# A change to a kernel

A Trainium2 kernel in raw Bass. Each change is traced through the code before it is run; then its result is given, and at the end why.

## The inputs

From the reference program:

~~~python
kernel_name = 'mk_gnn_ffn_d2_gnn_r8_2711c7'
~~~

The reference program's inputs, by name, type and shape:

~~~text
x: float32 [12500, 256]
src: int32 [212500]
dst: int32 [212500]
L0_gnn_W: float32 [256, 256]
L0_gnn_att_src: float32 [4, 64]
L0_gnn_att_dst: float32 [4, 64]
L0_gnn_bias: float32 [256]
L0_ffn_Wr: float32 [256, 8]
L0_ffn_br: float32 [8]
L0_ffn_W1: float32 [8, 256, 256]
L0_ffn_b1: float32 [8, 256]
L0_ffn_g1: float32 [8, 256]
L0_ffn_be1: float32 [8, 256]
L0_ffn_m1: float32 [8, 256]
L0_ffn_v1: float32 [8, 256]
L0_ffn_W2: float32 [8, 256, 256]
L0_ffn_b2: float32 [8, 256]
L0_ffn_g2: float32 [8, 256]
L0_ffn_be2: float32 [8, 256]
L0_ffn_m2: float32 [8, 256]
L0_ffn_v2: float32 [8, 256]
L0_ffn_Wo: float32 [8, 256, 256]
L0_ffn_bo: float32 [8, 256]
L1_gnn_W: float32 [256, 256]
L1_gnn_att_src: float32 [8, 32]
L1_gnn_att_dst: float32 [8, 32]
L1_gnn_bias: float32 [256]
L1_gnn_gamma: float32 [256]
L1_gnn_beta: float32 [256]
L1_ffn_W_gat: float32 [256, 16]
L1_ffn_att_src: float32 [4, 4]
L1_ffn_att_dst: float32 [4, 4]
L1_ffn_b_gat: float32 [16]
L1_ffn_ln_gamma: float32 [16]
L1_ffn_ln_beta: float32 [16]
L1_ffn_W1: float32 [4, 256, 512]
L1_ffn_b1: float32 [4, 512]
L1_ffn_W2: float32 [4, 512, 256]
L1_ffn_b2: float32 [4, 256]
L1_ffn_edge_index: int32 [2, 131072]
~~~

## The kernel

This version passes the check below. Parts that the changes do not touch are left out, as marked.

~~~python
from contextlib import ExitStack
import concourse.bass as bass
from concourse import mybir
ALU = mybir.AluOpType
ACT = mybir.ActivationFunctionType
AX = mybir.AxisListType
F32 = mybir.dt.float32
I32 = mybir.dt.int32
P = 128
NODES, DIM = 12500, 256
NB = -(-NODES // P)
CHUNK = 4
# ... lines 13 to 28 left out
LOT = 4
HELD = 21
SPAN = 32
class Ctx:
# ... lines 33 to 47 left out
    def sem(self, name):
        self.sems.append(self.nc.alloc_semaphore(f"{self.stage}_{name}"))
        return self.sems[-1]
class Link:
    def __init__(self, eng, sem, base=0):
        self.eng, self.sem, self.base, self.n = eng, sem, base, 0
    def on(self, eng):
        self.eng = eng
        return self
    def __call__(self, ins):
        self.n += 1
        ins.then_inc(self.sem, 1)
        self.eng.wait_ge(self.sem, self.base + self.n)
def make_constants(nc, c):
# ... lines 62 to 66 left out
    filled, shaped = c.sem("filled"), c.sem("shaped")
# ... lines 68 to 84 left out
def sort_keys(nc, K, name, src, dst, keys, tag, own, tables):
    M = keys[0].shape[1]
    LB, PB = M.bit_length() - 1, P.bit_length() - 1
    E = src.shape[0]
# ... lines 89 to 98 left out
    with Ctx(nc, name) as c:
# ... lines 100 to 104 left out
        assert tables.SLOTS == PB and tables.LOT == 8
        loaded, numbered, made, stepped, turned, moved = (
            c.sem(n) for n in ("loaded", "numbered", "made", "stepped", "turned", "moved"))
# ... lines 108 to 115 left out
        with nc.Block() as block:
            @block.sync
            def _(sp):
                for ap, t in ((src, srci), (dst, dsti)):
# ... lines 120 to 130 left out
            def _(dve):
# ... lines 132 to 179 left out
                for j in range(1, PB + 1):
                    if j < PB:
                        tables.count(dve, j, 0)
                    for q in range(Q):
                        dve.wait_ge(turned, (j - 1) * 2 * Q + q + 1)
                        (keep, turn), (o_keep, o_turn) = flips(j, across[q][:, :, :]), flips(
                            j, columns(keys[1 - now], q))
                        nc.vector.tensor_copy(o_keep, keep).then_inc(moved, 1)
                        ts(o_turn, turn, -1.0, None, ALU.mult).then_inc(moved, 1)
# ... lines 189 to 226 left out
class FirstTables:
    SLOTS, LOT, STORES = 7, 8, 4
    def __init__(self, nc, K, name, xin, ws, table, ready):
# ... lines 230 to 232 left out
        self.pairs = [range(s * self.LOT, min(s * self.LOT + self.LOT, self.N)) for s in range(self.SLOTS)]
        assert self.pairs[-1].stop == self.N and len(self.pairs[-1]) > 0
        self.done = [p.stop for p in self.pairs]
    def place(self, c):
        L, C = self.LOT, self.ws.shape[2]
# ... lines 238 to 246 left out
        self.x_in = [c.sem(f"x_in{s}") for s in range(2 * L)]
        self.stored = [c.sem(f"stored{s}") for s in range(self.STORES)]
        (self.counted, self.var_ready, self.sd_ready, self.inverted, self.scaled, self.xn_ready, self.xT_ready,
         self.xT_copied, self.h_ready, self.h_copied) = (c.sem(n) for n in (
# ... lines 251 to 266 left out
    def count(self, dve, slot, half):
        nc, mv = self.nc, self.mv[slot % 2]
        pairs = self.pairs[slot][half * self.LOT // 2:(half + 1) * self.LOT // 2]
        for n in pairs:
            dve.wait_ge(self.x_in[n % len(self.x)], 16 * (n // len(self.x) + 1))
            for j in range(2):
                m = nc.vector.bn_stats(self.stats[:, (n % self.LOT) * 2 + j, :], self.x[n % len(self.x)][:, j, :])
        if pairs:
            m.then_inc(self.counted, 1)
            dve.wait_ge(self.counted, sum(len(self.pairs[s]) > h * self.LOT // 2
                                          for s in range(slot + 1) for h in range(2) if (s, h) <= (slot, half)))
            for n in pairs:
                for j in range(2):
                    m = nc.vector.bn_aggr(mv[:, (n % self.LOT) * 2 + j, :], self.stats[:, (n % self.LOT) * 2 + j, :])
# ... lines 281 to 291 left out
    def even(self, act):
# ... lines 293 to 298 left out
        def norm(slot):
# ... lines 300 to 303 left out
            for n in self.pairs[slot]:
                for j in range(2):
                    q = (n % self.LOT) * 2 + j
                    m = nc.scalar.activation(self.xn[n % self.LOT][:, j, :], self.x[n % len(self.x)][:, j, :],
# ... lines 308 to 334 left out
    def multiply(self, pe, slot):
        nc, pairs = self.nc, self.pairs[slot]
        def turn(n):
# ... lines 338 to 340 left out
            for k in range(KC):
                for j in range(2):
                    mm = nc.tensor.transpose(self.xTp[n % 2][:, k, j, :], self.xn[n % self.LOT][:, j, k * P:(k + 1) * P],
# ... lines 344 to 354 left out
        for n in pairs[0:2]:
            turn(n)
        for n in pairs:
            rows(n)
            if n + 2 in pairs:
                turn(n + 2)
class RouterOrder:
    SLOTS, LOCAL, SEP, PIECES = 6, 4, 32, 7
    def __init__(self, nc, K, c, name, src, dst, sorted_keys, seps, firsts, start, count):
        self.nc, self.K, self.src, self.dst, self.start, self.count = nc, K, src, dst, start, count
        self.sorted_keys, self.seps, self.firsts = sorted_keys, seps, firsts
        self.words = sorted_keys.rearrange("(w o) -> w o", o=1)
        E = src.shape[0]
# ... lines 368 to 385 left out
        (self.loaded, self.numbered, self.made, self.stepped, self.turn_ready, self.turned, self.moved, self.emptied,
         self.settled, self.kept, self.firsts_in, self.row_ready, self.seps_in, self.word_ready, self.words_in,
         self.ended, self.start_in) = (c.sem(name + n) for n in (
             "loaded", "numbered", "made", "stepped", "turn_ready", "turned", "moved", "emptied", "settled", "kept",
             "firsts_in", "row_ready", "seps_in", "word_ready", "words_in", "ended", "start_in"))
    def load(self, sp):
        for ap, t in ((self.src, self.srci), (self.dst, self.dsti)):
# ... lines 393 to 411 left out
    def fetch_seps(self, pool, half):
# ... lines 413 to 415 left out
        for b in range(half * NB // 2, (half + 1) * NB // 2):
            self.nc.gpsimd.indirect_dma_start(self.near[:, b, :], None, self.seps,
                                              bass.IndirectOffsetOnAxis(ap=self.rowi[:, b:b + 1], axis=0))\
                .then_inc(self.seps_in, 16)
    def fetch_words(self, pool, half):
        if half == 0:
            pool.wait_ge(self.word_ready, 1)
        for b in range(half * NB // 2, (half + 1) * NB // 2):
            self.nc.gpsimd.indirect_dma_start(self.near[:, b, :].bitcast(I32), None, self.words,
                                              bass.IndirectOffsetOnAxis(ap=self.wordi[:, b:b + 1], axis=0))\
                .then_inc(self.words_in, 16)
    def turn(self, pe, banks, count):
# ... lines 428 to 433 left out
    def vector(self, dve, banks):
# ... lines 435 to 491 left out
        for j in range(1, self.PB + 1):
            now = j % 2
            for q, bank in enumerate(banks):
                dve.wait_ge(turned, turns + q + 1)
                (keep, turn), (o_keep, o_turn) = flips(j, bank[:, :, :]), flips(j, columns(keys[now], q))
                nc.vector.tensor_copy(o_keep, keep).then_inc(moved, 1)
                ts(o_turn, turn, -1.0, None, ALU.mult).then_inc(moved, 1)
# ... lines 499 to 562 left out
        for _ in range(self.SLOTS - 2):
# ... lines 564 to 576 left out
class EdgeSums:
    G, LAG = 42, 1
    def __init__(self, nc, K, c, cols, H, F, table, sorted_keys, start, count, nodes, made, fill, rsum, endi, has):
# ... lines 580 to 588 left out
        self.src = c.sb("resrc", [P, cols], I32)
# ... lines 590 to 599 left out
        self.rows_in = [c.sem(f"rerows_in{j}") for j in range(2)]
        (self.loaded, self.numbered, self.moved, self.ready, self.began_in, self.ad_in, self.piece, self.diff_ready,
         self.exp_ready, self.piece_done, self.kept) = (c.sem("re" + n) for n in (
# ... lines 603 to 618 left out
    def split_keys(self, dve):
        nc, cols, has, first, tmpn = self.nc, self.cols, self.has, self.first, self.tmpn
        dst, dstf, inner, before = self.dst, self.dstf, self.lone, self.run
# ... lines 622 to 626 left out
        link(ts(self.src[:, :], dst[:, 1:cols + 1], NODE_MASK, None, ALU.bitwise_and))
# ... lines 628 to 651 left out
    LOTS, AHEAD = 8, 4
    def fetch(self, pool, outputs):
# ... lines 654 to 656 left out
        nc.gpsimd.indirect_dma_start(self.began[:, :], None, self.table,
                                     bass.IndirectOffsetOnAxis(ap=self.head0[:, 0:1], axis=0)).then_inc(self.began_in, 16)
        for g in range(self.NG + 1):
# ... lines 660 to 662 left out
            lots = [col + n * j // self.LOTS for j in range(self.LOTS)]
            for u in range(col, col + n):
                if u in lots:
                    now = g * self.LOTS + lots.index(u) - self.AHEAD
                    if now > 0:
                        pool.wait_ge(outputs, now)
                nc.gpsimd.indirect_dma_start(self.rows[:, u, :], None, self.table,
                                             bass.IndirectOffsetOnAxis(ap=self.src[:, u:u + 1], axis=0))\
                    .then_inc(self.rows_in[g % 2], 16)
    def load(self, sp, g, col, n):
        if g > 0:
            sp.wait_ge(self.diff_ready, g)
        sp.dma_start(self.ad[:, 0:n, :], self.fill.rearrange("(p c) w -> p c w", p=P)[:, bass.ds(col, n), :])\
          .then_inc(self.ad_in, 16)
    def store(self, sp, g, col, n):
        sp.wait_ge(self.piece_done, g + 1)
        sp.dma_start(self.rsum.rearrange("(p c) w -> p c w", p=P)[:, bass.ds(col, n), :],
                     self.rows[:, bass.ds(col, n), :]).then_inc(self.kept, 16)
# ... lines 681 to 684 left out
    def highs(self, dve, g, col, n, landed):
# ... lines 686 to 689 left out
        first, inner, low = self.first[:, bass.ds(col, n)], self.inner[:, 0:n], self.low[:, 0:n]
        high = lambda a, b: self.rows[:, bass.ds(col + a, b - a), W:X]
# ... lines 692 to 699 left out
        dve.wait_ge(*landed)
        link(tt(score, self.rows[:, bass.ds(col, n), 0:H], ad, ALU.add))
# ... lines 702 to 713 left out
    def sums(self, dve, g, col, n):
# ... lines 715 to 717 left out
        rows = lambda a, b, c, d: self.rows[:, bass.ds(col + a, b - a), c:d]
# ... lines 719 to 730 left out
    def finish(self):
        nc, K, H, W, D, X, NG = self.nc, self.K, self.H, self.W, self.D, self.X, self.NG
        col, n = self.span(NG)
        with Ctx(nc, "rf") as c:
# ... lines 735 to 740 left out
            met, join = c.sb("met", [P, X]), c.sb("join", [P, 3, W])
            merged = c.sb("merged", [P, X])
            (ch, spread, rows_turned, step_ready, step_exp, state_ready, back, met_in, join_ready, join_exp, merge_ready,
             merge_out) = (c.sem(q) for q in (
                 "ch", "spread", "rows_turned", "step_ready", "step_exp", "state_ready", "back", "met_in", "join_ready",
                 "join_exp", "merge_ready", "merge_out"))
            with nc.Block() as block:
# ... lines 748 to 768 left out
                def _(pool):
                    pool.wait_ge(self.kept, 16 * (NG + 1))
                    nc.gpsimd.indirect_dma_start(met[:, :], None, self.rsum,
                                                 bass.IndirectOffsetOnAxis(ap=self.meeti[:, 0:1], axis=0))\
                        .then_inc(met_in, 16)
                    pool.wait_ge(merge_ready, 1)
                    nc.gpsimd.indirect_dma_start(self.rsum, bass.IndirectOffsetOnAxis(ap=self.goali[:, 0:1], axis=0),
# ... lines 776 to 819 left out
def edge_layout(nc, K, name, keys, cols, lay, lasts, arena):
    KB = cols // P
    assert keys.shape[1] == cols and KB % 4 == 0
    with Ctx(nc, name) as c:
# ... lines 824 to 832 left out
        before = c.sb("before", [P, 1])
# ... lines 834 to 839 left out
        (numbered, shifted, beside_in, src_ready, src_done, low_ready, low_done, mark_ready, reach_ready, kept, reach_in,
         head_ready, tallied, tally_ready, counted, cont_ready, scaled, turned, taken, stored, ch) = (c.sem(n) for n in (
# ... lines 842 to 848 left out
        here, there, after = nodef[:, 1:cols + 1], nodef[:, 0:cols], nodef[:, 2:cols + 2]
        with nc.Block() as block:
# ... lines 851 to 871 left out
            def _(pool):
                nc.gpsimd.iota(minus[:, :], [[0, 1]], base=-1, channel_multiplier=1).then_inc(numbered, 1)
                nc.gpsimd.iota(quadi[:, :], [[0, 1]], base=0, channel_multiplier=LOT).then_inc(numbered, 1)
# ... lines 875 to 883 left out
            def _(pe):
                def turn(g):
# ... lines 886 to 896 left out
                for g in range(len(groups) // 2):
                    turn(g)
                pe.wait_ge(mark_ready, 1)
                for g in range(len(groups) // 2, len(groups)):
                    turn(g)
# ... lines 902 to 911 left out
            def _(dve):
# ... lines 913 to 931 left out
                link(ts(work, node[:, :], P - 1, None, ALU.bitwise_and))
                dve.sem_inc(low_ready, 1)
                link(ts(pads, here, float(NB * P), -4.0 * P, ALU.is_ge, ALU.mult))
                dve.wait_ge(low_done, 1)
                link(stt(out=low, in0=low, scalar=-1.0, in1=pads, op0=ALU.mult, op1=ALU.add))
                dve.sem_inc(mark_ready, 1)
                dve.wait_ge(beside_in, 1)
                link(copy(nodef[:, 0:1], besidep[:, 0, 0:1]))
                link(copy(nodef[:, cols + 1:cols + 2], besidep[:, 0, 1:2]))
                link(nc.vector.memset(nodef[0:1, 0:1], -1.0))
                link(tt(ends[:, :, 0, :], tiled(here), tiled(there), ALU.not_equal))
                link(tt(ends[:, :, 1, :], tiled(here), tiled(after), ALU.not_equal))
                link(nc.vector.tensor_reduce(cont[:, :, :], ends[:, :, :, :], AX.X, ALU.max))
                link(ts(cont[:, :, :], cont[:, :, :], LOW, None, ALU.mult))
                dve.sem_inc(cont_ready, 1)
                for g in range(len(groups) // 2):
                    take(g)
                link(ts(headi[:, 0, :], tiled(node[:, :])[:, :, 0], P - 1, None, ALU.bitwise_and))
                link(ts(headi[:, 1, :], tiled(node[:, :])[:, :, 0], 7, None, ALU.arith_shift_right))
                link(copy(headf[:, :, :], headi[:, :, :]))
                dve.wait_ge(turned, len(groups) // 2)
                for q, t in enumerate((srcf, pads)):
                    link(tt(tiled(t), K["iota"][:, :].unsqueeze(1).to_broadcast([P, KB, P]),
                            headf[:, q, :].unsqueeze(2).to_broadcast([P, KB, P]), ALU.is_equal))
                dve.sem_inc(head_ready, 1)
                dve.wait_ge(numbered, 2)
                link(copy(before[:, :], minus[:, :]))
                link(ts(upto[:, :], K["iota"][:, :], before[:, 0:1], None, ALU.is_gt))
                for g in range(len(groups) // 2, len(groups)):
                    take(g)
                dve.wait_ge(tallied, 1)
                link(copy(tally[:, :], tallyp[:, 0, 0:NB]))
                dve.sem_inc(tally_ready, 1)
                dve.wait_ge(reach_in, 16)
                link(ts(away, reach[:, 0:cols], -1.0, before[:, 0:1], ALU.mult, ALU.add))
                link(ts(away, away, P - 1, None, ALU.bitwise_and))
                link(tt(step, reach[:, 1:cols + 1], reach[:, 0:cols], ALU.subtract))
                link(tt(side[:, :, 1], away, step, ALU.is_ge))
                dve.sem_inc(mark_ready, 1)
                dve.wait_ge(counted, 1)
                link(nc.vector.tensor_tensor_scan(tile[:, :], K["ones"][:, 0:NB], countp[:, 1, 0:NB], -1.0, ALU.mult,
                                                  ALU.add))
                link(tt(tile[:, :], tile[:, :], countp[:, 1, 0:NB], ALU.subtract))
                link(tt(tile[:, :], tile[:, :], countp[:, 0, 0:NB], ALU.add))
                link(copy(tilei[:, :], tile[:, :]))
                link(ts(rank[:, :], tilei[:, :], LOT - 1, None, ALU.bitwise_and))
                link(ts(tilei[:, :], tilei[:, :], 2, 9, ALU.arith_shift_right, ALU.logical_shift_left))
                link(tt(rank[:, :], rank[:, :], tilei[:, :], ALU.bitwise_or))
                assert LOT == 4 and P == 128
                link(tt(lasts, rank[:, :], quadi[:, 0:1].to_broadcast([P, NB]), ALU.bitwise_or))
def sum_messages(nc, K, name, tiles, H, table, lay, sums, room, beside):
    W, R, D, G, T = DIM + H, DIM + 2 * H, DIM // H, H // 4, SPAN
    N = tiles // T
    LOTS, LEAD, BANKS, RING = T // LOT, 3, 4, 4
    HEAD = T // 2
    STEPS = 19
    WC, AC = slice(DIM, DIM + H), slice(DIM, DIM + 2 * H)
    HELD = 4
    assert tiles % T == 0 and N % 2 == 1 and H % 4 == 0 and T % BANKS == 0 and LOTS % RING == 0 and LOTS % HELD == 0
    with Ctx(nc, name) as c:
        slot = [room[:, a * T * R:(a + 1) * T * R].rearrange("p (t r) -> p t r", r=R) for a in range(2)]
        now = room[:, 2 * T * R:2 * T * R + HELD * LOT * W].rearrange("p (s w) -> p s w", w=W)
        carried = c.sb("carried", [P, W])
        src = [c.sb(f"src{a}", [P, T], I32) for a in range(2)]
        side = [c.sb(f"side{a}", [P, T, 2]) for a in range(2)]
        mark, keep = ([side[a][:, :, q] for a in range(2)] for q in range(2))
        ends = [c.sb(f"ends{a}", [P, 2, P]) for a in range(2)]
        fm, lm = ([ends[a][:, q, :] for a in range(2)] for q in range(2))
        both_cont = [c.sb(f"cont{a}", [P, T, 2]) for a in range(2)]
        cont = [both_cont[a][:, :, :].rearrange("p t q -> p q t") for a in range(2)]
        to = [c.sb(f"to{q}", [P, LOT, P]) for q in range(RING)]
        inn, innt = c.sb("inn", [P, P]), c.sb("innt", [P, T])
        fill, fwd, ad, bwd = (c.sb(n, [P, G, P]) for n in ("fill", "fwd", "ad", "bwd"))
        score, low = c.sb("score", [P, 2, G, P]), c.sb("low", [P, G, P])
        tails, cin = c.sb("tails", [P, 2, G, T]), c.sb("cin", [P, 2, G, T])
        over = c.sb("over", [P, 2, G, T + 1])
        heads, cinb = c.sb("heads", [P, G, T]), c.sb("cinb", [P, G, T])
        passb = c.sb("passb", [P, G, T + 1])
        fixc = c.sb("fixc", [P, G])
        asrc = c.sb("asrc", [P, 2 * H, T])
        fix = c.sb("fix", [1, H])
        sump = [c.ps(f"sump{j}", [P, 512]) for j in range(BANKS)]
        inp, backp, firstp, fixp = (c.ps(n, [P, 512]) for n in ("inp", "backp", "firstp", "fixp"))
        src_in, meta_in, landed = ([c.sem(f"{n}{a}") for a in range(2)] for n in ("src_in", "meta_in", "landed"))
        (a_turned, d_turned, f_turned, weighed, exp_ready, fix_exp, fix_ready, fixed, corrected, msg_ready, cleared,
         scanned, picked, absolute, to_ready, summed, added, passed) = (c.sem(n) for n in (
             "a_turned", "d_turned", "f_turned", "weighed", "exp_ready", "fix_exp", "fix_ready", "fixed", "corrected",
             "msg_ready", "cleared", "scanned", "picked", "absolute", "to_ready", "summed", "added", "passed"))
        held = [c.sem(f"held{s}") for s in range(HELD)]
        METAS = 1 + P // T + 1
        with nc.Block() as block:
            @block.sync
            def _(sp):
                def load_src(a, k):
                    sp.dma_start(src[a][:, :], lay["srcs"][:, bass.ds(k * T, T)]).then_inc(src_in[a], 16)
                def load_meta(a, k):
                    sp.dma_start(side[a][:, :, :], lay["side"][:, bass.ds(k * T, T), :]).then_inc(meta_in[a], 16)
                    for q in range(P // T):
                        sp.dma_start(ends[a][q * T:(q + 1) * T, :, :].rearrange("t q e -> t (q e)"),
                                     lay["ends"][bass.ds(k * (2 * T * P), 2 * T * P)].rearrange("(t e) -> t e", e=2 * P))\
                          .then_inc(meta_in[a], 16)
                    sp.dma_start(both_cont[a][:, :, :].rearrange("p t q -> p (t q)"),
                                 lay["cont"][bass.ds(k * (2 * T), 2 * T)].partition_broadcast(P))\
                      .then_inc(meta_in[a], 16)
                def again(a, k, turn):
                    sp.wait_ge(landed[a], turn * (16 * T) + 16 * T)
                    load_src(a, k)
                    if k > 2:
                        keep_lots(k - 3, range(LOTS // 2, LOTS))
                        load_meta(1 - a, k - 1)
                    keep_lots(k - 2, range(LOTS // 2))
                def keep_lots(k, lots):
                    for q in lots:
                        sp.wait_ge(added, k * T + (q + 1) * LOT + BANKS)
                        s = q % HELD
                        sp.dma_start(sums[bass.ds((k * LOTS + q) * P, P), :],
                                     now[:, s * LOT:(s + 1) * LOT, :].rearrange("p u w -> p (u w)"))\
                          .then_inc(held[s], 16)
                for a in range(2):
                    load_src(a, a)
                    load_meta(a, a)
                if beside is not None:
                    beside(sp)
                again(0, 2, 0)
                for i in range(N // 2 - 1):
                    again(1, i * 2 + 3, i)
                    again(0, i * 2 + 4, i + 1)
                keep_lots(N - 3, range(LOTS // 2, LOTS))
                load_meta(0, N - 1)
                for k in (N - 2, N - 1):
                    keep_lots(k, range(LOTS))
                for s in range(HELD):
                    sp.wait_ge(held[s], N * LOTS // HELD * 16)
            @block.gpsimd
            def _(pool):
                def gather(a, u):
                    nc.gpsimd.indirect_dma_start(
                        slot[a][:, u, :], None, table,
                        bass.IndirectOffsetOnAxis(ap=src[a][:, u:u + 1], axis=0)).then_inc(landed[a], 16)
                def again(i, r):
# ... lines 1072 to 1077 stand in the diff
                for a in range(2):
                    pool.wait_ge(src_in[a], 16)
                    pool.sem_inc(passed, 1)
                    for u in range(T):
                        gather(a, u)
                for i in range(N // 2 - 1):
                    for r in range(2):
                        again(i, r)
                again(N // 2 - 1, 0)
            @block.scalar
            def _(act):
                def rows_to(a, k, q, turn):
                    act.wait_ge(meta_in[a], turn * (16 * METAS) + 16 * METAS)
                    act.wait_ge(summed, k * T + (q + 1) * LOT)
                    s = q % RING
                    for u in range(LOT):
                        ab = nc.scalar.activation(to[s][:, u, :], K["iota"][:, :], ACT.Abs,
                                                  bias=mark[a][:, q * LOT + u:q * LOT + u + 1])
                    ab.then_inc(absolute, 1)
                    act.wait_ge(absolute, k * LOTS + q + 1)
                    nc.scalar.activation(to[s][:, :, :], to[s][:, :, :], ACT.Relu, bias=K["ones"][:, 0:1], scale=-1.0)\
                      .then_inc(to_ready, 1)
                def weights(a, k):
                    act.wait_ge(d_turned, k + 1)
                    nc.scalar.activation(slot[a][:, :, WC], backp[:, 0:G * P].rearrange("p (h t) -> p t h", t=T),
                                         ACT.Exp).then_inc(exp_ready, 1)
                    act.wait_ge(f_turned, k + 1)
                    nc.scalar.activation(fix[0:1, :], firstp[0:1, 0:G * P].rearrange("p (h t) -> p h t", t=T)[:, :, 0],
                                         ACT.Exp).then_inc(fix_exp, 1)
                def pick(a, k, turn):
                    act.wait_ge(landed[a], turn * (16 * T) + 16 * T)
                    act.wait_ge(weighed, k * STEPS)
                    nc.scalar.copy(asrc[:, :, :], slot[a][:, :, AC].rearrange("p t h -> p h t")).then_inc(picked, 1)
                def early(a, k, turn):
                    rows_to(a, k, 0, turn)
                    weights(a, k)
                    for q in range(1, LOTS // 2 + 1):
                        rows_to(a, k, q, turn)
                def late(a, k, turn):
                    for q in range(LOTS // 2 + 1, LOTS):
                        rows_to(a, k, q, turn)
                act.sem_inc(summed, RING * LOT)
                pick(0, 0, 0)
                early(0, 0, 0)
                for i in range(N // 2 - 1):
                    pick(1, i * 2 + 1, i)
                    late(0, i * 2, i)
                    early(1, i * 2 + 1, i)
                    pick(0, i * 2 + 2, i + 1)
                    late(1, i * 2 + 1, i)
                    early(0, i * 2 + 2, i + 1)
                pick(1, N - 2, N // 2 - 1)
                late(0, N - 3, N // 2 - 1)
                early(1, N - 2, N // 2 - 1)
                late(1, N - 2, N // 2 - 1)
                pick(0, N - 1, N // 2)
                early(0, N - 1, N // 2)
                late(0, N - 1, N // 2)
            @block.tensor
            def _(pe):
                def turn_in(k):
                    pe.wait_ge(picked, k + 1)
                    for g in range(2 * G):
                        mm = nc.tensor.transpose(inp[:, g * P:(g + 1) * P],
                                                 asrc[:, 4 * g:4 * g + 4, :].rearrange("p h t -> p (h t)"),
                                                 K["ident"][:, :])
                    mm.then_inc(a_turned, 1)
                def turn_back(k):
                    pe.wait_ge(weighed, k * STEPS + 17)
                    for g in range(G):
                        mm = nc.tensor.transpose(backp[:, g * P:(g + 1) * P], low[:, g, :], K["ident"][:, :])
                    mm.then_inc(d_turned, 1)
                    pe.wait_ge(weighed, k * STEPS + 19)
                    for g in range(G):
                        mm = nc.tensor.transpose(firstp[0:1, g * P:(g + 1) * P], fixc[:, g:g + 1], K["ident"][:, :])
                    mm.then_inc(f_turned, 1)
                def correct(k):
                    pe.wait_ge(to_ready, k * LOTS + 1)
                    pe.wait_ge(fix_ready, k + 1)
                    nc.tensor.matmul(fixp[:, 0:H], to[0][0:1, 0, :], fix[0:1, :], start=True, stop=True)\
                      .then_inc(fixed, 1)
                def add_up(a, k, u):
                    if u % LOT == 0:
                        pe.wait_ge(to_ready, k * LOTS + u // LOT + 1)
                    pe.wait_ge(msg_ready, k * T + u + 1)
                    nc.tensor.matmul(sump[u % BANKS][:, 0:W], to[u // LOT % RING][:, u % LOT, :], slot[a][:, u, 0:W],
                                     start=True, stop=True).then_inc(summed, 1)
                def early(a, k):
                    for u in range(HEAD):
                        add_up(a, k, u)
                        if u == 1:
                            correct(k)
                def both(b, a, k):
                    turn_in(k)
                    for u in range(HEAD, T):
                        if u == HEAD + 15:
                            turn_back(k)
                        add_up(b, k - 1, u)
                    early(a, k)
                turn_in(0)
                turn_back(0)
                early(0, 0)
                for i in range(N // 2 - 1):
                    both(0, 1, i * 2 + 1)
                    both(1, 0, i * 2 + 2)
                both(0, 1, N - 2)
                for u in range(HEAD, T):
                    add_up(1, N - 2, u)
                turn_in(N - 1)
                turn_back(N - 1)
                early(0, N - 1)
                for u in range(HEAD, T):
                    add_up(0, N - 1, u)
            @block.vector
            def _(dve):
# ... lines 1193 to 1196 left out
                def weigh(s, a, k, turn):
                    done = lambda n: dve.wait_ge(weighed, k * STEPS + n)
                    halved = lambda n: dve.wait_ge(scanned, k * 5 + n)
                    if s == 0:
                        dve.wait_ge(meta_in[a], turn * (16 * METAS) + 16 * METAS)
# ... lines 1202 to 1303 left out
                def add(a, k, u, alone=False):
                    before = now[:, (u - 1) % (HELD * LOT), :]
# ... lines 1306 to 1316 left out
                    if u % LOT == 0:
                        s = u // LOT % HELD
                        if u // LOT < HELD:
                            if k > 0:
                                dve.wait_ge(held[s], k * (LOTS // HELD * 16))
                        else:
                            dve.wait_ge(held[s], k * (LOTS // HELD * 16) + 16 * (u // LOT // HELD))
                    dve.wait_ge(summed, k * T + u + 1 + RING * LOT)
                    stt(out=now[:, u % (HELD * LOT), :], in0=before, scalar=keep[a][:, u:u + 1],
# ... lines 1326 to 1333 left out
                def both(o, a, k, turn):
                    for s in range(HEAD):
                        weigh(s, a, k, turn)
# ... lines 1337 to 1346 left out
                nc.vector.memset(now[:, HELD * LOT - 1, :], 0.0).then_inc(added, BANKS)
# ... lines 1348 to 1371 left out
class Sums:
    def __init__(self, nc, c, sums, lasts, acc):
        self.nc, self.rows, self.lasts, self.acc = nc, sums.rearrange("r (u w) -> (r u) w", u=LOT), lasts, acc
        self.arrived = [c.sem(f"sums_arrived{s}") for s in range(2)]
        self.ready = c.sem("sums_ready")
        self.b, self.n, self.due = 0, 0, [0, 0]
    def fetch(self, pool, blocks):
# ... lines 1379 to 1381 left out
        for b in range(self.b, self.b + blocks):
            self.nc.gpsimd.indirect_dma_start(self.acc[:, b % self.acc.shape[1], :], None, self.rows,
                                              bass.IndirectOffsetOnAxis(ap=self.lasts[:, b:b + 1], axis=0))\
# ... lines 1385 to 1391 left out
    def landed(self, eng, n, blocks):
        eng.wait_ge(self.arrived[n % 2], 16 * blocks * (n // 2 + 1))
def begin(nc, c, x, xp, arena, fill, layers):
    extra = ROWS - NODES
    copied = c.sem("x_copied")
# ... lines 1397 to 1401 left out
    with Ctx(nc, "begin") as s:
        loaded, cleared, ch = s.sem("loaded"), s.sem("cleared"), s.sem("ch")
# ... lines 1404 to 1438 left out
def node_tables(nc, K, name, xin, ws, table, bias):
# ... lines 1440 to 1442 left out
    with Ctx(nc, name) as c:
# ... lines 1444 to 1455 left out
        (var_ready, sd_ready, scaled, off_ready, xn_ready, xT_ready, xT_copied, h_ready, h_copied, counted, more_in,
         blank) = (
            c.sem(n) for n in ("var_ready", "sd_ready", "scaled", "off_ready", "xn_ready", "xT_ready", "xT_copied",
                               "h_ready", "h_copied", "counted", "more_in", "blank"))
        x_in = [c.sem(f"x_in{s}") for s in range(XS)]
        stored = [c.sem(f"stored{s}") for s in range(HS)]
        xv = xin.rearrange("(b p) d -> p b d", p=P)
        tv = table.rearrange("(b p) d -> p b d", p=P)
        with nc.Block() as block:
# ... lines 1465 to 1547 left out
            def _(pe):
                def turn(n):
# ... lines 1550 to 1564 left out
                turn(0)
                for n in range(N):
                    if n + 1 < N:
                        turn(n + 1)
# ... lines 1569 to 1576 left out
def finish_and_route(nc, K, name, acc, H, xin, xout, gamma, ws, table, keep, arena, sums, start, count, fill):
    D = DIM // H
    N, R, AHEAD, LATE = NB // 2, 4, 10, 8
# ... lines 1580 to 1583 left out
    with Ctx(nc, name) as c:
        rden = c.sb("rden", [P, NB, H])
        begins, starti = c.sb("begins", [P, NB]), c.sb("starti", [P, NB], I32)
        dest = c.sem("dest")
# ... lines 1588 to 1602 left out
        (par_in, inverted, divided, counted, var_ready, sd_ready, scaled, off_ready, normed, gained, done,
         counted2, var2_ready, sd2_ready, scaled2, off2_ready, xn_ready, xT_ready, xT_copied, h_ready, h_copied,
         kept, placed) = (c.sem(n) for n in (
# ... lines 1606 to 1608 left out
        x_in = [c.sem(f"x_in{s}") for s in range(R)]
        stored = [c.sem(f"stored{s}") for s in range(R)]
# ... lines 1611 to 1614 left out
        with nc.Block() as block:
# ... lines 1616 to 1631 left out
            def _(pool):
                for n in range(AHEAD):
                    sums.fetch(pool, 2)
                for n in range(N):
# ... lines 1636 to 1642 left out
                    for b in range(2 * n, 2 * n + 2):
                        nc.gpsimd.indirect_dma_start(fill, bass.IndirectOffsetOnAxis(ap=starti[:, b:b + 1], axis=0),
# ... lines 1645 to 1692 left out
            def _(pe):
                def turn(n):
# ... lines 1695 to 1711 left out
                turn(0)
                for n in range(N):
                    if n + 1 < N:
                        turn(n + 1)
                    multiply(n)
            @block.vector
            def _(dve):
                tt, stt = nc.vector.tensor_tensor, nc.vector.scalar_tensor_tensor
                def invert(n):
                    sums.landed(dve, n, 2)
# ... lines 1722 to 1799 left out
def mixing_weights(nc, c, name, arena, wr, br, w1, b1, bn1, w2, b2, bn2, wo, bo):
# ... lines 1801 to 1803 left out
    w = {"wrs": c.sb(f"{name}wrs", [P, KC, NE]), "brs": c.sb(f"{name}brs", [P, NE]), "bos": c.sb(f"{name}bos", [P, NE, DIM]),
         "par": c.sb(f"{name}par", [P, 2, 5, NE * KC]), "w_in": c.sem(f"{name}w_in"), "big_in": [c.sem(f"{name}big_in{q}") for q in range(3)],
# ... lines 1806 to 1821 left out
def mix_experts(nc, K, name, acc, H, bias, xin, xout, beta, lifted, w, order, sums):
# ... lines 1823 to 1828 left out
    LINKS, XLINKS, AHEAD = 6, 6, 2
    at = lambda i, J: slice(i % HELD * CHUNK, i % HELD * CHUNK + J)
    with Ctx(nc, name) as c:
# ... lines 1832 to 1845 left out
        (par_ready, root_ready, x_in, var_ready, sd_ready, xn_ready, xT_ready, xT_copied, logits_ready,
         scores_ready, exp_ready, biased, h1_ready, h1_done, h2_ready, h2_done, y_ready,
         y_used, x_used, ysum_ready, stored, passed, ch, normalised, bias_in, raised,
         lifted_out) = (c.sem(n) for n in (
# ... lines 1850 to 1855 left out
        with nc.Block() as block:
            @block.sync
            def _(sp):
# ... lines 1859 to 1862 left out
                def load(i, J=CHUNK):
                    sp.wait_ge(x_used, i + 1)
                    sp.dma_start(x[:, 0:J, :], xv[:, bass.ds(i * CHUNK + CHUNK, J), :]).then_inc(x_in, 16)
# ... lines 1866 to 1873 left out
            def _(pool):
                def store(i, J=CHUNK):
                    pool.wait_ge(ysum_ready, i + 1)
                    rows = acc[:, at(i, J), 0:DIM]
                    pool.dma_start(ov[:, bass.ds(i * CHUNK, J), :], rows).then_inc(stored, 16)
# ... lines 1879 to 1882 left out
                    pool.dma_start(lv[:, bass.ds(i * CHUNK, J), :], rows).then_inc(lifted_out, 16)
# ... lines 1884 to 1945 left out
            def _(pe):
                pe.wait_ge(w_in, 16 * w["loads"])
                def turn(i, J=CHUNK):
# ... lines 1949 to 1962 left out
                def step(i, J, later, level=None):
# ... lines 1964 to 1975 left out
                    for e in range(NE):
# ... lines 1977 to 1982 left out
                        elif later:
                            if level is not None:
                                pe.wait_ge(order.emptied, level + 1)
                            turn(i + 1, later)
# ... lines 1987 to 1997 left out
                        if level is not None and e in (0, 5):
                            order.turn(pe, tp, level * 2 + (1 if e == 0 else 2))
                turn(0)
# ... lines 2001 to 2091 left out
def expert_weights(nc, c, name, arena, w1, b1, w2, b2):
    NE, _, HID = w1.shape
# ... lines 2094 to 2098 left out
    w = {"w1s": parts[0].rearrange("p (e k h) -> p e k h", e=NE, k=KC),
         "w2s": parts[1].rearrange("p (e k h) -> p e k h", e=NE, k=HC),
         "b2s": parts[2].rearrange("p (e d) -> p e d", e=NE), "b1s": c.sb(f"{name}b1s", [P, NE * HC]),
         "w_in": c.sem(f"{name}w_in"), "rest": arena[:, at:]}
# ... lines 2103 to 2112 left out
def expert_outputs(nc, K, name, xin, z, w, edges, room):
# ... lines 2114 to 2122 left out
    with Ctx(nc, name) as c:
# ... lines 2124 to 2133 left out
        (x_in, var_ready, sd_ready, xn_ready, xT_ready, xT_copied, h_ready, h_done, y_ready, y_used, z_ready,
         z_free, stored, passed, ch) = (c.sem(n) for n in names)
        xv = xin.rearrange("(b p) d -> p b d", p=P)
        zv = z.rearrange("(b p) f -> p b f", p=P)
        with nc.Block() as block:
            @block.sync
            def _(sp):
                sp.dma_start(x[:, :, :], xv[:, 0:CHUNK, :]).then_inc(x_in, 16)
                edges.load_keys(sp)
                def step(i, J, later, g=None):
                    if later:
                        sp.wait_ge(xn_ready, i + 1)
                        sp.dma_start(x[:, 0:later, :], xv[:, bass.ds(i * CHUNK + CHUNK, later), :]).then_inc(x_in, 16)
                    for e in range(NE):
                        sp.wait_ge(z_ready, i * NE + e + 1)
                        sp.dma_start(zv[:, bass.ds(i * CHUNK, J), e * DIM:(e + 1) * DIM], zs[e % 2][:, 0:J, :])\
# ... lines 2150 to 2166 left out
            def _(pool):
                assert edges.LOTS == 2 * NE and (edges.NG + 1) * edges.LOTS - 1 - edges.AHEAD <= (NCH - 1) * 2 * NE + LAST // 2 * NE
# ... lines 2169 to 2204 left out
            def _(pe):
                def turn(i, J=CHUNK):
# ... lines 2207 to 2218 left out
                def step(i, J, later):
                    Q = J // 2
                    for e in range(NE):
# ... lines 2222 to 2226 left out
                        if e == NE - 2 and later:
                            turn(i + 1, later)
# ... lines 2229 to 2238 left out
                turn(0)
# ... lines 2240 to 2286 left out
def choose_and_sum(nc, K, name, rsum, endi, has, H, NE, asn, adn, hn, bias, gamma, beta, xin, z, out, arena):
# ... lines 2288 to 2292 left out
    with Ctx(nc, name) as c:
# ... lines 2294 to 2311 left out
        (par_in, score_ready, own_ready, var_ready, sd_ready, top_ready, exp_ready, ch, gated, spread_ready, begun, summed,
         done) = (
            c.sem(n) for n in ("par_in", "score_ready", "own_ready", "var_ready", "sd_ready", "top_ready",
                               "exp_ready", "ch", "gated", "spread_ready", "begun", "summed", "done"))
        sums_in = [c.sem(f"sums_in{q}") for q in range(len(PARTS))]
        x_in = [c.sem(f"x_in{s}") for s in range(XS)]
        stored = [c.sem(f"stored{s}") for s in range(YS)]
        xv, zv = xin.rearrange("(b p) d -> p b d", p=P), z.rearrange("(b p) f -> p b f", p=P)
        ov = out[0:(NB - 2) * P, :].rearrange("(b p) d -> p b d", p=P)
        with nc.Block() as block:
# ... lines 2322 to 2333 left out
            def _(pool):
                for q, (a, b) in enumerate(PARTS):
                    for u in range(a, b):
                        nc.gpsimd.indirect_dma_start(sums[:, u, :], None, rsum,
                                                     bass.IndirectOffsetOnAxis(ap=endi[:, u:u + 1], axis=0))\
# ... lines 2339 to 2484 left out
def gnn_two_layers(nc, a, out):
    def dram(name, shape, dt=F32):
        return nc.dram_tensor(name, shape, dt).ap()
    with Ctx(nc, "k") as c:
# ... lines 2489 to 2516 left out
        E = a["src"].shape[0]
# ... lines 2518 to 2525 left out
        sums = [dram(f"sums{q}", (tiles // LOT * P, LOT * (DIM + heads[q]))) for q in range(2)]
        htab = [dram(f"htab{q}", (NB * P, DIM + 2 * heads[q])) for q in range(2)]
        with Ctx(nc, "so") as s:
            keys = [s.sb(f"keys{j}", [P, slots]) for j in range(2)]
            sort_keys(nc, K, "sk", a["src"], a["dst"], keys, KEY | 1 << NODE_BITS, True,
# ... lines 2531 to 2565 left out
_INS = ['x', 'src', 'dst', 'L0_gnn_W', 'L0_gnn_att_src', 'L0_gnn_att_dst', 'L0_gnn_bias', 'L0_ffn_Wr', 'L0_ffn_br',
# ... lines 2567 to 2587 left out
~~~

## The check

Each version is built for the chip and then run in the instruction-level simulator with its race detector on. The run must end, and the outputs must be finite and agree with the reference within bounds. A version can fail by a data race, a semaphore race, a deadlock, NaN or inf, wrong values, a read of memory that it has not written, or a refusal by the build. The simulator fills memory that was never written with NaN and refuses most reads of bytes that still belong to an earlier tile.

## Change 1, to the kernel above

~~~diff
--- before.py
+++ after.py
@@ -1072,6 +1072,10 @@
                     pool.wait_ge(src_in[r], i * 16 + 32)
                     for q in range(LOTS):
                         pool.wait_ge(summed, i * (2 * T) + r * T + (q + 1) * LOT + RING * LOT)
+                        if q > 1:
+                            pool.wait_ge(landed[r], (i + 1) * (16 * T) + 16 * LOT * (q - 1))
+                        else:
+                            pool.wait_ge(landed[1 - r], (i + r) * (16 * T) + 16 * (T + LOT * (q - 1)))
                         pool.sem_inc(passed, 1)
                         for u in range(LOT):
                             gather(r, q * LOT + u)
~~~

### Trace

1. The single hunk sits in `again(i, r)` on the Pool queue in `sum_messages`. Before each lot's `pool.sem_inc(passed, 1)` it adds one wait. For q > 1 the wait is on `landed[r]`, at `(i + 1) * (16 * T) + 16 * LOT * (q - 1)`. For q = 0 and 1 it is on `landed[1 - r]`, at `(i + r) * (16 * T) + 16 * (T + LOT * (q - 1))`. No buffer, bank, shape or index changes, and every new name already exists in scope.

2. Constants: T = SPAN = 32, LOT = 4, LOTS = 8, RING = 4, so 16 * T = 512 and one lot adds 64. `landed` is raised only by `gather`, with `.then_inc(landed[a], 16)` on each indirect DMA. The prologue issues 32 gathers into each slot, so each semaphore ends that part at 512.

3. Can a new wait ask for more than has been issued? Trip i = 0, r = 0: q = 0 asks `landed[1]` for 0 + 16 * 28 = 448, and 512 is issued. q = 1 asks for 512, equal to the issue. q = 2 asks `landed[0]` for 512 + 64 = 576, with 32 + 8 = 40 gathers issued, or 640. q = 7 asks for 512 + 384 = 896, with 32 + 28 = 60 issued, or 960.

4. Trip i = 0, r = 1: `landed[0]` has been issued up to 1024. q = 0 asks for 512 + 448 = 960 and q = 1 for 1024. q = 2 then asks `landed[1]` for 576 out of 640. Middle trip i = 3, r = 0: `landed[1]` stands at 4 * 512 = 2048 issued. q = 0 asks for 1536 + 448 = 1984 and q = 1 for 2048.

5. The last call is `again(N // 2 - 1, 0)`. `landed[1]` has had one prologue and N // 2 - 1 rounds, or N // 2 times 512. q = 1 asks for exactly (i + 1) * 512, the same number. Every threshold is covered by gathers earlier on Pool, and those DMAs need nothing further from Pool to complete. The new waits close no cycle, so a hang is ruled out.

6. Do the waits endanger data? The gather still follows `src_in[r]` and the `summed` waits, so a slot column is overwritten no earlier than before. SP reloads `src[a]` only after the full `turn * (16 * T) + 16 * T`, which is unchanged. Holding Pool back adds delay only, and values would remain right. The increments of `passed` keep their count and order.

7. Does each wait name a definite set of increments? Take q = 2 of i = 0, r = 0. q = 1 made sure only that `landed[1]` was full. On `landed[0]` the eight gathers of lots 0 and 1 have been issued, with at most Pool's `summed` waits between them, and those say nothing about the landing of these new gathers. The threshold 576 means 64 increments out of 128 that may be in flight. Lot 0's four DMAs can supply them, but so can lot 1's, or a mix of single-engine +1s.

8. Is there an order on the queue that makes it lot 0? The Trainium skill, in "DMA: Bandwidth & Descriptors", says a DMA's 16 counts come from engines that finish independently, and that DMAs in flight on one semaphore can fill each other's count. It asks for one semaphore per in-flight slot. It also says nothing orders DMAs across the engines. Pool issue order therefore does not settle it.

9. Is q = 0 any different? At i = 0, r = 0 the prologue put 32 gathers on `landed[1]` with no wait between them, and 448 is 28 of 32. Any 28 gathers' worth of increments reaches it. Even if the later q = 1 wait at 512 is unambiguous, it comes after this one and does not repair it.

10. Did the former waits have this property? The printed waits on `landed`, in `again` on SP and `pick` on ACT, are at whole multiples of 512. SP issues the next load of `src[a]` only after that full count, and Pool waits for that load before a new round. So no later gather can contribute to those waits. Except at q = 1, the new thresholds fall inside a round; this is a new kind of wait. `held[s]`, `rows_in[g % 2]` and `x_in{s}` likewise split streams by slot or piece.

11. Weighing: no deadlock, no changed data order, no space or operand matter. The fault is the partial count on a semaphore shared by concurrent gathers. It is present on every schedule from the first `again(0, 0)`, at q = 0 with 448 of 512, and again at q = 2. The dependent data are otherwise guarded, so no data race or wrong value should precede it. The forecast is a semaphore race report. The remaining doubt is whether the detector treats one Pool queue's increments as ordered.

Verdict before the run: it fails with a semaphore race (chance of passing: 12 in 100).

### Result

The version failed with a semaphore race.

~~~text
SemaphoreRace: Pool (I-4464) waits for semaphore $113 g0sm_landed1 >= 448, which can be met by Pool (I-4367) (incremented it to 16), Pool (I-4370) (incremented it to 32), Pool (I-4373) (incremented it to 48), Pool (I-4376) (incremented it to 64), Pool (I-4379) (incremented it to 80), Pool (I-4382) (incremented it to 96), Pool (I-4385) (incremented it to 112), Pool (I-4388) (incremented it to 128), Pool (I-4391) (incremented it to 144), Pool (I-4394) (incremented it to 160), Pool (I-4397) (incremented it to 176), Pool (I-4400) (incremented it to 192), Pool (I-4403) (incremented it to 208), Pool (I-4406) (incremented it to 224), Pool (I-4409) (incremented it to 240), Pool (I-4412) (incremented it to 256), Pool (I-4415) (incremented it to 272), Pool (I-4418) (incremented it to 288), Pool (I-4421) (incremented it to 304), Pool (I-4424) (incremented it to 320), Pool (I-4427) (incremented it t
~~~

## Trying a fix

Step 9 found this fault: the message's `landed1 >= 448` is the q = 0 wait, 28 of 32 unordered prologue gathers. Step 7's 576 on `landed[0]` has the same slip. Splitting each semaphore by lot parity keeps the two-lot lag and makes every wait take a full issued count.

~~~diff
--- before.py
+++ after.py
@@ -1013,5 +1013,6 @@
         sump = [c.ps(f"sump{j}", [P, 512]) for j in range(BANKS)]
         inp, backp, firstp, fixp = (c.ps(n, [P, 512]) for n in ("inp", "backp", "firstp", "fixp"))
-        src_in, meta_in, landed = ([c.sem(f"{n}{a}") for a in range(2)] for n in ("src_in", "meta_in", "landed"))
+        src_in, meta_in = ([c.sem(f"{n}{a}") for a in range(2)] for n in ("src_in", "meta_in"))
+        landed = [[c.sem(f"landed{a}_{h}") for h in range(2)] for a in range(2)]
         (a_turned, d_turned, f_turned, weighed, exp_ready, fix_exp, fix_ready, fixed, corrected, msg_ready, cleared,
          scanned, picked, absolute, to_ready, summed, added, passed) = (c.sem(n) for n in (
@@ -1035,5 +1036,6 @@
                       .then_inc(meta_in[a], 16)
                 def again(a, k, turn):
-                    sp.wait_ge(landed[a], turn * (16 * T) + 16 * T)
+                    for h in range(2):
+                        sp.wait_ge(landed[a][h], (turn + 1) * (8 * T))
                     load_src(a, k)
                     if k > 2:
@@ -1068,5 +1070,5 @@
                     nc.gpsimd.indirect_dma_start(
                         slot[a][:, u, :], None, table,
-                        bass.IndirectOffsetOnAxis(ap=src[a][:, u:u + 1], axis=0)).then_inc(landed[a], 16)
+                        bass.IndirectOffsetOnAxis(ap=src[a][:, u:u + 1], axis=0)).then_inc(landed[a][u // LOT % 2], 16)
                 def again(i, r):
                     pool.wait_ge(src_in[r], i * 16 + 32)
@@ -1074,7 +1076,7 @@
                         pool.wait_ge(summed, i * (2 * T) + r * T + (q + 1) * LOT + RING * LOT)
                         if q > 1:
-                            pool.wait_ge(landed[r], (i + 1) * (16 * T) + 16 * LOT * (q - 1))
+                            pool.wait_ge(landed[r][q % 2], (i + 1) * (8 * T) + 16 * LOT * (q // 2))
                         else:
-                            pool.wait_ge(landed[1 - r], (i + r) * (16 * T) + 16 * (T + LOT * (q - 1)))
+                            pool.wait_ge(landed[1 - r][q], (i + r + 1) * (8 * T))
                         pool.sem_inc(passed, 1)
                         for u in range(LOT):
@@ -1110,5 +1112,6 @@
                                          ACT.Exp).then_inc(fix_exp, 1)
                 def pick(a, k, turn):
-                    act.wait_ge(landed[a], turn * (16 * T) + 16 * T)
+                    for h in range(2):
+                        act.wait_ge(landed[a][h], (turn + 1) * (8 * T))
                     act.wait_ge(weighed, k * STEPS)
                     nc.scalar.copy(asrc[:, :, :], slot[a][:, :, AC].rearrange("p t h -> p h t")).then_inc(picked, 1)
~~~

Before lot q goes out, every gather issued on its parity semaphore is counted: 256 per round, plus 64 for each earlier lot of that parity. Later gathers follow that wait on Pool. SP and ACT wait for both halves, so slot data stay guarded. Two more semaphores are needed, against the 256 on the core, of which some are reserved. The main risk is a left-out line that still takes `landed[a]` as one semaphore; all printed uses are changed. Chance of passing: 90 in 100.

The patched version passed the check.

The run confirms that the split clears the report with no deadlock or wrong value; the patched version was not run on a chip. It cures the fault and keeps the two-lot lag, except that the first q = 0 wait no longer covers lots 1, 3 and 5 of slot 1's prologue.

## Why change 1 failed

The rule comes from the message and from the Trainium skill's "DMA: Bandwidth & Descriptors": engines finish independently, and DMAs in flight on one semaphore can fill each other's count. Before the change, each wait on `landed` took a slot's whole round, and the next round's gathers were ordered after that count through SP's reload of `src[a]`.

On a chip the count is equally ambiguous. In the printed code, though, reuse and reading of the slot still rest on the `summed`, `src_in` and full `landed` waits, so an early pass would only loosen the pacing of Pool. The objection is likely the checker's alone (not run).

The trace in hindsight. Step 9 decided it, and step 8 supplied the rule. Step 7 has one slip: between the gathers of lots 0 and 1 stands not only a `summed` wait but also the added q = 1 wait on `landed[1]`. That wait says nothing about `landed[0]` either, so the step's conclusion holds. The result settles the doubt left in step 11: issue from the single Pool queue does not make these increments ordered for the checker. The partial count at q = 2, 64 of the 128 that may be in flight, was a second case of the same fault; the patched version removes it with `landed[r][q % 2]`, on which lot 1 no longer counts.

To carry over. When a change adds a wait on a DMA semaphore below the total that the DMAs already issued on it can raise, check whether other DMAs in flight can supply that count. A wait for one lot is definite when it takes everything issued on its semaphore so far and later increments are ordered after the wait or after the increments that it counted. Where another lot may be in flight that the wait is not meant to cover, that lot needs such an order or a different semaphore.
